# A change to a kernel

A Trainium2 kernel in Tile for eight cores. Each change is traced through the code before it is run; then its result is given, and at the end why.

## The inputs

The reference program's inputs, by name, type and shape, before any split over the cores:

~~~text
L0_attn_x: bfloat16 [16, 256, 128]
L0_attn_W_qkv: bfloat16 [128, 384]
L0_attn_b_qkv: bfloat16 [384]
L0_attn_W_out: bfloat16 [128, 128]
L0_attn_b_out: bfloat16 [128]
L0_ffn_ln1_g: bfloat16 [128]
L0_ffn_ln1_b: bfloat16 [128]
L0_ffn_attn_w: bfloat16 [128, 128]
L0_ffn_ln2_g: bfloat16 [128]
L0_ffn_ln2_b: bfloat16 [128]
L0_ffn_gate_w: bfloat16 [8, 128]
L0_ffn_gate_proj: bfloat16 [8, 512, 128]
L0_ffn_up_proj: bfloat16 [8, 512, 128]
L0_ffn_down_proj: bfloat16 [8, 128, 512]
~~~

## The kernel

This version passes the check below.

~~~python
from contextlib import ExitStack
import concourse.bass as bass
import concourse.tile as tile
from concourse import mybir
from concourse.kernels.custom_comms.mesh import tile_mesh_allgather_device
AF = mybir.ActivationFunctionType
ALU = mybir.AluOpType
AX = mybir.AxisListType
F32 = mybir.dt.float32
BF = mybir.dt.bfloat16
RANKS = ("core_a", "core_b", "hbm")
NE, NI, H = 8, 512, 128
NB, S = 2, 256
EPS = 1e-5
SCALE = 1.0 / (128.0 ** 0.5)
def input_shard_spec():
    return {"L0_attn_x": (RANKS, None, None)}
def kernel(tc, ins, outs):
    nc = tc.nc
    out = outs[0]
    x = ins["L0_attn_x"]
    with ExitStack() as es:
        cst = es.enter_context(tc.sbuf_pool(name="cst", bufs=1))
        wrk = es.enter_context(tc.sbuf_pool(name="wrk", bufs=2))
        act = es.enter_context(tc.sbuf_pool(name="act", bufs=4))
        pp = es.enter_context(tc.psum_pool(name="pp", bufs=8))
        manual = ExitStack()
        manual.enter_context(tc.manual_schedule())
        def ps(shape, dt=F32):
            return pp.tile(shape, dt, name="ps", tag="ps")
        WT = cst.tile([128, 3, 128], BF, name="WT")
        nc.sync.dma_start_transpose(out=WT[:], in_=ins["L0_attn_W_qkv"][:, :])
        xT = cst.tile([128, 1, NB * S], BF, name="xT")
        nc.sync.dma_start_transpose(out=xT[:], in_=x[:, :, :].rearrange("b s d -> (b s) d"))
        colb = cst.tile([128, 8], BF, name="colb")
        def col_load(j, nm, eng):
            eng.dma_start(out=colb[:, j : j + 1], in_=ins[nm][:].rearrange("(d o) -> d o", o=1))
        idf = cst.tile([128, 128], F32, name="idf")
        nc.vector.memset(idf[:], 0.0)
        col_load(3, "L0_ffn_ln1_g", nc.gpsimd)
        nc.gpsimd.affine_select(out=idf[:], in_=idf[:], compare_op=ALU.not_equal, fill=1.0, base=0, pattern=[[-1, 128]], channel_multiplier=1)
        aw = cst.tile([128, 128], BF, name="aw")
        nc.scalar.dma_start(out=aw[:], in_=ins["L0_ffn_attn_w"][:, :])
        nc.scalar.dma_start(out=colb[:, 0:3], in_=ins["L0_attn_b_qkv"][:].rearrange("(c d) -> d c", c=3))
        wo = cst.tile([128, 128], BF, name="wo")
        nc.scalar.dma_start(out=wo[:], in_=ins["L0_attn_W_out"][:, :])
        nc.scalar.preload_act_table_set("natural_log_exp_and_others")
        col_load(4, "L0_ffn_ln1_b", nc.gpsimd)
        col_load(7, "L0_attn_b_out", nc.gpsimd)
        col_load(6, "L0_ffn_ln2_b", nc.gpsimd)
        col_load(5, "L0_ffn_ln2_g", nc.gpsimd)
        gwb = cst.tile([128, 8], BF, name="gwb")
        nc.gpsimd.dma_start(out=gwb[:], in_=ins["L0_ffn_gate_w"][:, :].rearrange("e h -> h e"))
        gT = cst.tile([128, NE * NI], BF, name="gT")
        uT = cst.tile([128, NE * NI], BF, name="uT")
        dT = cst.tile([128, 4, NE * H], BF, name="dT")
        gsrc = ins["L0_ffn_gate_proj"][:, :, :].rearrange("e i h -> (e i) h")
        usrc = ins["L0_ffn_up_proj"][:, :, :].rearrange("e i h -> (e i) h")
        dsrc = ins["L0_ffn_down_proj"][:, :, :].rearrange("e h i -> (e h) i")
        for q in range(2):
            r = slice(q * 2048, (q + 1) * 2048)
            rd = slice(q * 512, (q + 1) * 512)
            nc.sync.dma_start_transpose(out=gT[:, r].unsqueeze(1), in_=gsrc[r, :])
            nc.sync.dma_start_transpose(out=uT[:, r].unsqueeze(1), in_=usrc[r, :])
            nc.sync.dma_start_transpose(out=dT[:, :, rd], in_=dsrc[rd, :])
        wz = cst.tile([128, 512], BF, name="wz")
        nc.vector.memset(wz[:], 0.0)
        warm = ps([128, 512])
        for _ in range(4):
            nc.tensor.matmul(warm[:], lhsT=wz[:, 0:128], rhs=wz[:], start=True, stop=True)
        epsc = cst.tile([128, 2], F32, name="epsc")
        nc.vector.memset(epsc[:, 0:1], EPS)
        nc.vector.memset(epsc[:, 1:2], EPS * EPS)
        mhalf = cst.tile([128, 4], F32, name="mhalf")
        nc.vector.memset(mhalf[:], -0.5)
        CA = cst.tile([128, 256], BF, name="CA")
        CAf = cst.tile([128, 256], F32, name="CAf")
        cen, cenf = CA[:, 0:128], CAf[:, 0:128]
        nc.vector.tensor_scalar(cen, idf[:], -1.0 / 128, None, op0=ALU.add)
        nc.vector.tensor_scalar(cenf, idf[:], -1.0 / 128, None, op0=ALU.add)
        idb = cst.tile([128, 128], BF, name="idb")
        nc.vector.tensor_copy(idb[:], idf[:])
        idh = cst.tile([128, 128], BF, name="idh")
        nc.vector.tensor_scalar(idh[:], idf[:], 0.5, None, op0=ALU.mult)
        CAl = cst.tile([128, 128], BF, name="CAl")
        colf = cst.tile([128, 8], F32, name="colf")
        W2 = cst.tile([128, 2, 256], BF, name="W2")
        Mq = cst.tile([128, 2, 128], BF, name="Mq")
        c1 = cst.tile([128, 128], F32, name="c1")
        cG = cst.tile([128, 1], F32, name="cG")
        g1f = cst.tile([128, 1], F32, name="g1f")
        c0c = cst.tile([128, 1], BF, name="c0c")
        gwf = cst.tile([128, 8], F32, name="gwf")
        gwg = cst.tile([128, 8], F32, name="gwg")
        cl = cst.tile([128, 8], F32, name="cl")
        q1 = cst.tile([128, 128], F32, name="q1")
        ceng = cst.tile([128, 128], F32, name="ceng")
        P1 = cst.tile([128, 128], F32, name="P1")
        b1bc = cst.tile([128, 128], F32, name="b1bc")
        b2bc = cst.tile([128, 128], F32, name="b2bc")
        g2, b2 = colf[:, 5:6], colf[:, 6:7]
        W = {}
        def pmm(nm, shape, lhsT, rhs):
            W[nm] = ps(shape)
            nc.tensor.matmul(W[nm][:], lhsT=lhsT, rhs=rhs, start=True, stop=True)
        class P:
            def M():
                pmm("M", [128, 128], WT[:, 0, :], WT[:, 1, :])
            def Mh():
                nc.scalar.activation(Mq[:, 0, :], W["M"][:], AF.Copy, scale=SCALE)
            def Ml():
                nc.vector.scalar_tensor_tensor(Mq[:, 1, :], W["M"][:], SCALE, Mq[:, 0, :], op0=ALU.mult, op1=ALU.subtract)
            def cg():
                pmm("cg", [128, 1], WT[:, 1, :], colb[:, 0:1])
            def cge():
                nc.vector.tensor_scalar(cG[:], W["cg"][:], SCALE, None, op0=ALU.mult)
            def ceng():
                nc.vector.tensor_copy(g1f[:], colb[:, 3:4])
                nc.vector.tensor_scalar(ceng[:], cenf, g1f[:], None, op0=ALU.mult)
            def q1():
                pmm("q1", [128, 128], aw[:], cen)
            def q1e():
                nc.vector.tensor_copy(q1[:], W["q1"][:])
            def P1():
                pmm("P1", [128, 128], wo[:], WT[:, 2, :])
            def P1e():
                nc.scalar.copy(P1[:], W["P1"][:])
            def ca():
                pmm("ca", [128, 128], ceng[:], q1[:])
            def cae():
                nc.scalar.copy(CAf[:, 128:256], W["ca"][:])
            def cahl():
                nc.gpsimd.tensor_copy(CA[:, 128:256], CAf[:, 128:256])
                nc.gpsimd.tensor_tensor(CAl[:], CAf[:, 128:256], CA[:, 128:256], op=ALU.subtract)
            def c0():
                pmm("c0", [128, 1], wo[:], colb[:, 2:3])
            def c0e():
                nc.vector.tensor_tensor(c0c[:], W["c0"][:], colb[:, 7:8], op=ALU.add)
            def w2():
                pmm("w2", [128, 256], P1[:], CAf[:])
            def w2h():
                nc.scalar.copy(W2[:, 0, :], W["w2"][:])
            def w2l():
                nc.vector.tensor_tensor(W2[:, 1, :], W["w2"][:], W2[:, 0, :], op=ALU.subtract)
            def pool1():
                nc.gpsimd.tensor_copy(b1bc[:], colb[:, 4:5].to_broadcast([128, 128]))
            def pool2():
                nc.gpsimd.tensor_copy(colf[:, 5:7], colb[:, 5:7])
                nc.gpsimd.tensor_copy(b2bc[:], colb[:, 6:7].to_broadcast([128, 128]))
                nc.gpsimd.tensor_scalar(gwf[:], gwb[:], 0.5, None, op0=ALU.mult)
                nc.gpsimd.tensor_scalar(gwg[:], gwf[:], g2, None, op0=ALU.mult)
            def c1():
                pmm("c1", [128, 128], b1bc[:], q1[:])
            def c1e():
                nc.scalar.copy(c1[:], W["c1"][:])
            def cl():
                pmm("cl", [128, 8], b2bc[:], gwf[:])
            def cle():
                nc.vector.tensor_copy(cl[:], W["cl"][:])
            def silu():
                nc.scalar.preload_act_table_set("silu_and_others")
            def warm():
                for _ in range(1):
                    nc.tensor.matmul(warm[:], lhsT=wz[:, 0:128], rhs=wz[:], start=True, stop=True)
        mine = [cst.tile([128, 2, 128], BF, name=f"mine{b}") for b in range(NB)]
        yh = [cst.tile([128, 2, 128], F32, name=f"yh{b}") for b in range(NB)]
        t16 = [cst.tile([128, S], BF, name=f"t16{b}") for b in range(NB)]
        tcb = [cst.tile([128, NE, S], BF, name=f"tcb{b}") for b in range(NB)]
        cbt = [cst.tile([128, 2, 8], BF, name=f"cb{b}") for b in range(NB)]
        class Batch:
            def __init__(self, b):
                self.b = b
                self.xb = xT[:, 0, b * S : (b + 1) * S]
                self.xbj = self.xb.rearrange("h (p j) -> h j p", j=2)
                t = lambda nm, sh, dt=F32: cst.tile(sh, dt, name=f"{nm}{b}")
                self.G = t("G", [128, S], BF)
                self.nmx, self.sm, self.ri = t("nmx", [128, 2]), t("sm", [128, 2]), t("ri", [128, 2])
                self.e, self.p = t("e", [128, 2, S]), t("p", [128, 2, S], BF)
                self.pT = t("pT", [128, 2, 2, 128], BF)
                self.vv = t("vv", [128, 2, 256], BF)
                self.ss, self.L, self.R = t("ss", [128, 2]), t("L", [128, 2, 2]), t("R", [128, 2, 2])
                self.A, self.hh = t("A", [128, 2, 128]), t("hh", [128, 2, 128])
                self.ss2, self.L2, self.R2 = t("ss2", [128, 2]), t("L2", [128, 2]), t("R2", [128, 2])
                self.th, self.hT = t("th", [128, 2, 128], BF), t("hT", [128, 2, 128])
                self.lg, self.m8, self.ta, self.mk = (t(n, [128, 2, 8]) for n in ("lg", "m8", "ta", "mk"))
                self.nhs = t("nhs", [128, 2])
                self.s_p, self.pT_p, self.z_p, self.tT_p = [0, 0], [0, 0], [0, 0], [0, 0]
            def g(self):
                self.G_p = ps([128, S])
                for i in range(2):
                    nc.tensor.matmul(self.G_p[:], lhsT=Mq[:, i, :], rhs=self.xb, start=i == 0, stop=i == 1)
            def gea(self):
                nc.scalar.activation(self.G[:], self.G_p[:], AF.Identity, bias=cG[:])
            def ged(self):
                nc.vector.tensor_scalar(self.G[:], self.G_p[:], cG[:], None, op0=ALU.add)
            def s(self, j):
                self.s_p[j] = ps([128, S])
                Gj = self.G[:].rearrange("h (p j) -> h j p", j=2)
                nc.tensor.matmul(self.s_p[j][:], lhsT=Gj[:, j, :], rhs=self.xb, start=True, stop=True)
            def mx(self, j):
                nc.vector.tensor_reduce(self.nmx[:, j : j + 1], self.s_p[j][:], axis=AX.X, op=ALU.max, negate=True)
            def ex(self, j):
                nc.scalar.activation(self.e[:, j, :], self.s_p[j][:], AF.Exp, bias=self.nmx[:, j : j + 1], accum_out=self.sm[:, j : j + 1])
            def pr(self, j):
                nc.vector.reciprocal(self.ri[:, j : j + 1], self.sm[:, j : j + 1])
                nc.vector.tensor_scalar(self.p[:, j, :], self.e[:, j, :], self.ri[:, j : j + 1], None, op0=ALU.mult)
            def pt(self, j):
                self.pT_p[j] = ps([128, 2, 128], BF)
                for kc in range(2):
                    nc.tensor.transpose(self.pT_p[j][:, kc, :], self.p[:, j, kc * 128 : (kc + 1) * 128], idb[:])
            def ped(self, j):
                nc.vector.tensor_copy(self.pT[:, j], self.pT_p[j][:])
            def pea(self, j):
                nc.scalar.copy(self.pT[:, j], self.pT_p[j][:])
            def v(self):
                self.v_p = ps([128, 2, 256])
                for kc in range(2):
                    for i in range(2):
                        nc.tensor.matmul(self.v_p[:, kc, :], lhsT=self.xb[:, kc * 128 : (kc + 1) * 128], rhs=W2[:, i, :], start=i == 0, stop=i == 1)
            def ve(self):
                nc.scalar.copy(self.vv[:], self.v_p[:])
            def zx(self, j):
                self.z_p[j] = ps([128, 2, 128])
                zj = self.z_p[j][:].rearrange("p a h -> p (a h)")
                nc.tensor.matmul(zj, lhsT=self.xbj[:, j, :], rhs=CA[:], start=True, stop=False)
                nc.tensor.matmul(zj, lhsT=c0c[:].to_broadcast([128, 128]), rhs=CA[:], start=False, stop=False)
                nc.tensor.matmul(self.z_p[j][:, 1, :], lhsT=self.xbj[:, j, :], rhs=CAl[:], start=False, stop=False, skip_group_check=True)
            def zp(self, j):
                zj = self.z_p[j][:].rearrange("p a h -> p (a h)")
                for kc in range(2):
                    nc.tensor.matmul(zj, lhsT=self.pT[:, j, kc, :], rhs=self.vv[:, kc, :], start=False, stop=kc == 1)
            def sq(self, j):
                junk = wrk.tile([128, 128], BF, name="junk_a")
                nc.scalar.activation(junk[:], self.z_p[j][:, 0, :], AF.Square, accum_out=self.ss[:, j : j + 1])
            def ln(self):
                nc.scalar.activation(self.L[:, 0, :], self.ss[:], AF.Ln, bias=epsc[:, 0:1], scale=1.0 / 128)
                nc.scalar.activation(self.L[:, 1, :], self.ss[:], AF.Ln, bias=epsc[:, 1:2], scale=(1.0 + EPS) / 128)
                nc.scalar.activation(self.R[:], self.L[:], AF.Exp, scale=-0.5)
            def lnp(self):
                nc.vector.tensor_scalar(self.L[:, 0, :], self.ss[:], 1.0 / 128, EPS, op0=ALU.mult, op1=ALU.add)
                nc.vector.tensor_scalar(self.L[:, 1, :], self.ss[:], (1.0 + EPS) / 128, EPS * EPS, op0=ALU.mult, op1=ALU.add)
                nc.gpsimd.tensor_tensor(self.R[:].rearrange("p a b -> p (a b)"), self.L[:].rearrange("p a b -> p (a b)"), mhalf[:], op=ALU.pow)
            def A1(self, j):
                nc.vector.scalar_tensor_tensor(self.A[:, j, :], self.z_p[j][:, 1, :], self.R[:, 1, j : j + 1], c1[:], op0=ALU.mult, op1=ALU.add)
            def h(self, j):
                nc.vector.scalar_tensor_tensor(self.hh[:, j, :], self.z_p[j][:, 0, :], self.R[:, 0, j : j + 1], self.A[:, j, :], op0=ALU.mult, op1=ALU.add)
            def sha(self, j):
                junk = wrk.tile([128, 128], BF, name="junk_a")
                nc.scalar.activation(junk[:], self.hh[:, j, :], AF.Square, accum_out=self.ss2[:, j : j + 1])
            def shd(self, j):
                junk = wrk.tile([128, 128], BF, name="junk_v")
                nc.vector.scalar_tensor_tensor(junk[:], self.hh[:, j, :], 1.0, self.hh[:, j, :], op0=ALU.mult, op1=ALU.mult, accum_out=self.ss2[:, j : j + 1])
            def r2(self, j):
                nc.vector.tensor_scalar(self.L2[:, j : j + 1], self.ss2[:, j : j + 1], 1.0 / 128, EPS, op0=ALU.mult, op1=ALU.add)
                order["pow", self.b, j] = nc.gpsimd.tensor_tensor(self.R2[:, j : j + 1], self.L2[:, j : j + 1], mhalf[:, 0:1], op=ALU.pow)
            def ht(self):
                self.hT_p = ps([128, 2, 128])
                for j in range(2):
                    nc.tensor.transpose(self.hT_p[:, j, :], self.hh[:, j, :], idf[:])
            def hte(self):
                nc.scalar.copy(self.hT[:], self.hT_p[:])
            def t(self, j):
                nc.vector.tensor_scalar(self.th[:, j, :], self.hh[:, j, :], self.R2[:, j : j + 1], None, op0=ALU.mult)
            def tt(self, j):
                self.tT_p[j] = ps([128, 128], BF)
                nc.tensor.transpose(self.tT_p[j][:], self.th[:, j, :], idb[:])
            def tea(self, j):
                nc.scalar.activation(t16[self.b][:, j * 128 : (j + 1) * 128], self.tT_p[j][:], AF.Identity, bias=b2, scale=g2)
            def ted(self, j):
                nc.vector.tensor_scalar(t16[self.b][:, j * 128 : (j + 1) * 128], self.tT_p[j][:], g2, b2, op0=ALU.mult, op1=ALU.add)
            def lp(self):
                self.l_p = ps([128, 2, 8])
                for j in range(2):
                    nc.tensor.matmul(self.l_p[:, j, :], lhsT=self.hT[:, j, :], rhs=gwg[:], start=True, stop=True)
            def lg1(self, j):
                nc.vector.scalar_tensor_tensor(self.lg[:, j, :], self.l_p[:, j, :], self.R2[:, j : j + 1], cl[:], op0=ALU.mult, op1=ALU.add)
            def m81(self, j):
                nc.vector.max(self.m8[:, j, :], self.lg[:, j, :])
            def nh(self, j):
                nc.vector.scalar_tensor_tensor(self.nhs[:, j : j + 1], self.m8[:, j, 0:1], -1.0, self.m8[:, j, 1:2], op0=ALU.mult, op1=ALU.subtract)
            def tn(self, j):
                nc.scalar.activation(self.ta[:, j, :], self.lg[:, j, :], AF.Tanh, bias=self.nhs[:, j : j + 1], scale=2.0)
            def mk1(self, j):
                nc.vector.tensor_scalar(self.mk[:, j, :], self.lg[:, j, :], self.m8[:, j, 1:2], None, op0=ALU.is_ge)
            def rt(self, j):
                self.lg1(j), self.m81(j), self.nh(j), self.tn(j), self.mk1(j)
            def cb(self, j):
                nc.vector.scalar_tensor_tensor(cbt[self.b][:, j, :], self.ta[:, j, :], 1.0, self.mk[:, j, :], op0=ALU.add, op1=ALU.mult)
            def y(self):
                b = self.b
                nc.gpsimd.tensor_scalar(yh[b][:], self.hh[:], 2.0, None, op0=ALU.mult)
                nc.gpsimd.tensor_tensor(yh[b][:], yh[b][:], self.A[:], op=ALU.subtract)
        order = {}
        def after(inst, *prev):
            for q in prev:
                tc.add_manual_dep(inst.ins, q.ins.name, mybir.DependencyInfo(mybir.DependencyClass.NoSync, mybir.DependencyReason.DATA), reason="issue order")
            return inst
        def combine(b, j, eg):
            es_ = slice(eg * 4, eg * 4 + 4)
            js = slice(j * 128, j * 128 + 128)
            cb_p = ps([128, 4, 128])
            for eo in range(4):
                ei = eg * 4 + eo
                nc.tensor.matmul(cb_p[:, eo, :], lhsT=cbt[b][:, j, ei : ei + 1].to_broadcast([128, 128]), rhs=idh[:], start=True, stop=True)
            tb = t16[b][:, js].unsqueeze(1).to_broadcast([128, 4, 128])
            if b == 0 and j == 0 and eg == 0:
                nc.vector.tensor_tensor(tcb[b][:, es_, js], cb_p[:], tb, op=ALU.mult)
                return
            cbs = wrk.tile([128, 4, 128], BF, name="cbs")
            nc.scalar.copy(cbs[:], cb_p[:])
            order["tcb"] = nc.gpsimd.tensor_tensor(tcb[b][:, es_, js], cbs[:], tb, op=ALU.mult)
        accs = {}
        steps = [(b, j, e) for b in range(NB) for j in range(2) for e in range(NE)]
        gps, aps = {}, {}
        def emit_g(k):
            b, j, e = steps[k]
            g_p = ps([128, 4, 128])
            for ic in range(4):
                c = e * NI + ic * 128
                nc.tensor.matmul(g_p[:, ic, :], lhsT=gT[:, c : c + 128], rhs=t16[b][:, j * 128 : j * 128 + 128], start=True, stop=True)
            sg = act.tile([128, 4, 128], BF, name="sg")
            order["sil"] = nc.scalar.activation(sg[:], g_p[:], AF.Silu)
            gps[k] = sg
        def emit_u(k):
            b, j, e = steps[k]
            u_p = ps([128, 4, 128])
            for ic in range(4):
                c = e * NI + ic * 128
                nc.tensor.matmul(u_p[:, ic, :], lhsT=uT[:, c : c + 128], rhs=tcb[b][:, e, j * 128 : j * 128 + 128], start=True, stop=True)
            a = act.tile([128, 4, 128], BF, name="a")
            nc.vector.tensor_tensor(a[:], u_p[:], gps.pop(k)[:], op=ALU.mult)
            aps[k] = a
        def emit_d(k):
            b, j, e = steps[k]
            if e == 0:
                accs[b, j] = ps([128, 128])
            acc, a = accs[b, j], aps.pop(k)
            for ic in range(4):
                nc.tensor.matmul(acc[:], lhsT=a[:, ic, :], rhs=dT[:, ic, e * H : (e + 1) * H], start=e == 0 and ic == 0, stop=e == NE - 1 and ic == 3)
            if e == NE - 1:
                finish(b, j)
        every0 = cst.tile([128, 8, 256], BF, name="every0")
        every1 = [cst.tile([128, 8, 128], BF, name=f"every1{j}") for j in range(2)]
        ov = out[:, :, :].rearrange("(r b) (p j) h -> b p r j h", b=2, j=2)
        groups = [list(range(8))]
        def finish(b, j):
            z2 = wrk.tile([128, 128], F32, name="z2")
            nc.vector.tensor_tensor(z2[:], accs[b, j][:], yh[b][:, j, :], op=ALU.add)
            st = wrk.tile([128, 6], F32, name="st")
            mv = wrk.tile([128, 2], F32, name="mv")
            nc.vector.bn_stats(st[:], z2[:])
            nc.vector.bn_aggr(mv[:], st[:])
            L = wrk.tile([128, 1], F32, name="Lf")
            R = wrk.tile([128, 1], F32, name="Rf")
            if (b, j) != (1, 1):
                nc.vector.tensor_scalar(L[:], mv[:, 1:2], EPS, None, op0=ALU.add)
                nc.gpsimd.tensor_tensor(R[:], L[:], mhalf[:, 0:1], op=ALU.pow)
            else:
                nc.scalar.activation(L[:], mv[:, 1:2], AF.Ln, bias=epsc[:, 0:1])
                nc.scalar.activation(R[:], L[:], AF.Exp, scale=-0.5)
            nc.vector.tensor_scalar(mine[b][:, j, :], z2[:], mv[:, 0:1], R[:], op0=ALU.subtract, op1=ALU.mult)
            if b == 0 and j == 1:
                tile_mesh_allgather_device(tc, every0[:], mine[b][:].rearrange("p j h -> p (j h)"), "R p f -> S p R f", replica_groups=groups)
                nc.sync.dma_start(out=ov[0].rearrange("p r j h -> p r (j h)"), in_=every0[:])
            if b == 1:
                tile_mesh_allgather_device(tc, every1[j][:], mine[b][:, j, :], "R p f -> S p R f", replica_groups=groups)
                nc.sync.dma_start(out=ov[1][:, :, j, :], in_=every1[j][:])
        B = [Batch(0), Batch(1)]
        def run(text):
            for w in text.split():
                nm, _, arg = w.partition(".")
                if not arg:
                    getattr(P, nm)()
                else:
                    getattr(B[int(arg[0])], nm)(*[int(c) for c in arg[1:]])
        run("""
            M Mh Ml q1 q1e cg cge P1 P1e ceng warm g.0 gea.0 ca cae g.1 ged.1 cahl
            s.00 s.01 mx.00 ex.00 mx.01 w2 w2h s.10 s.11 mx.10 ex.01 pr.00 c0 w2l pt.00 v.0 pool1
            pr.01 ped.00 c0e ex.10 ve.0 pt.01 pea.01 mx.11 zx.00 zx.01 ex.11 pr.10 c1 v.1 zp.00 zp.01 c1e pt.10 pr.11 pool2
            sq.00 sq.01 ln.0 ve.1 silu pt.11 cl ped.10 ped.11 cle zx.10 zx.11
            A1.00 A1.01 h.00 h.01 shd.00 r2.00 shd.01 r2.01 zp.10 zp.11 ht.0 hte.0 warm
            t.00 t.01 tt.00 ted.00 lp.0 tt.01 lg1.00 m81.00 nh.00 tn.00 tea.01 mk1.00 lg1.01 m81.01 nh.01 cb.00
        """)
        emit_g(0)
        combine(0, 0, 0)
        run("tn.01 mk1.01 sq.10 sq.11 lnp.1 cb.01")
        emit_g(1)
        inter = {
            0: "y.0", 1: "A1.10", 2: "h.10 sha.10", 3: "A1.11", 4: "r2.10 h.11 sha.11", 5: "t.10 tt.10 ht.1 hte.1", 6: "r2.11 tea.10",
            7: "lp.1 t.11 tt.11", 8: "tea.11 lg1.10 m81.10 nh.10 tn.10", 9: "mk1.10 cb.10 lg1.11 m81.11 nh.11 tn.11", 10: "mk1.11 cb.11 y.1",
        }
        comb = {0: (0, 0, 1), 4: (0, 1, 0), 6: (0, 1, 1), 12: (1, 0, 0), 14: (1, 0, 1), 18: (1, 1, 0), 20: (1, 1, 1)}
        n = len(steps)
        for k in range(n + 2):
            if k + 2 < n:
                emit_g(k + 2)
                if k + 2 == n - 1:
                    after(nc.scalar.preload_act_table_set("natural_log_exp_and_others"), order["sil"])
            if k < n:
                emit_u(k)
            if k in comb:
                combine(*comb[k])
            if k == 14:
                tc.hold_ready_signals(groups, order["tcb"].ins)
            if k >= 2:
                emit_d(k - 2)
            run(inter.get(k, ""))
            if k == 10:
                manual.close()
~~~

## The check

Each version is built for the chip and then run in the instruction-level simulator with its race detector on. The run must end, and the outputs must be finite and agree with the reference within bounds. A version can fail by a data race, a semaphore race, a deadlock, NaN or inf, wrong values, a read of memory that it has not written, or a refusal by the build. The simulator fills memory that was never written with NaN and refuses most reads of bytes that still belong to an earlier tile. Tile gives a tile its slot at its first write; tiles of one tag take their slots in the order in which the code first writes them, while other ready work may be reordered; a deadlock over slots is found when the kernel is built.

## Change 1, to the kernel above

~~~diff
--- before.py
+++ after.py
@@ -23,11 +23,13 @@
         cst = es.enter_context(tc.sbuf_pool(name="cst", bufs=1))
         wrk = es.enter_context(tc.sbuf_pool(name="wrk", bufs=2))
         act = es.enter_context(tc.sbuf_pool(name="act", bufs=4))
+        drp = es.enter_context(tc.tile_pool(name="drp", bufs=1, space=bass.MemoryType.DRAM))
         pp = es.enter_context(tc.psum_pool(name="pp", bufs=8))
         manual = ExitStack()
         manual.enter_context(tc.manual_schedule())
         def ps(shape, dt=F32):
             return pp.tile(shape, dt, name="ps", tag="ps")
+        nc.scalar.preload_act_table_set("natural_log_exp_and_others")
         WT = cst.tile([128, 3, 128], BF, name="WT")
         nc.sync.dma_start_transpose(out=WT[:], in_=ins["L0_attn_W_qkv"][:, :])
         xT = cst.tile([128, 1, NB * S], BF, name="xT")
@@ -44,7 +46,6 @@
         nc.scalar.dma_start(out=colb[:, 0:3], in_=ins["L0_attn_b_qkv"][:].rearrange("(c d) -> d c", c=3))
         wo = cst.tile([128, 128], BF, name="wo")
         nc.scalar.dma_start(out=wo[:], in_=ins["L0_attn_W_out"][:, :])
-        nc.scalar.preload_act_table_set("natural_log_exp_and_others")
         col_load(4, "L0_ffn_ln1_b", nc.gpsimd)
         col_load(7, "L0_attn_b_out", nc.gpsimd)
         col_load(6, "L0_ffn_ln2_b", nc.gpsimd)
@@ -80,8 +81,6 @@
         nc.vector.tensor_scalar(cenf, idf[:], -1.0 / 128, None, op0=ALU.add)
         idb = cst.tile([128, 128], BF, name="idb")
         nc.vector.tensor_copy(idb[:], idf[:])
-        idh = cst.tile([128, 128], BF, name="idh")
-        nc.vector.tensor_scalar(idh[:], idf[:], 0.5, None, op0=ALU.mult)
         CAl = cst.tile([128, 128], BF, name="CAl")
         colf = cst.tile([128, 8], F32, name="colf")
         W2 = cst.tile([128, 2, 256], BF, name="W2")
@@ -162,8 +161,9 @@
             def warm():
                 for _ in range(1):
                     nc.tensor.matmul(warm[:], lhsT=wz[:, 0:128], rhs=wz[:], start=True, stop=True)
-        mine = [cst.tile([128, 2, 128], BF, name=f"mine{b}") for b in range(NB)]
-        yh = [cst.tile([128, 2, 128], F32, name=f"yh{b}") for b in range(NB)]
+        yf = [cst.tile([128, 2, 128], F32, name=f"yf{b}") for b in range(NB)]
+        yh = [cst.tile([128, 2, 2, 128], BF, name=f"yh{b}") for b in range(NB)]
+        cbs = [cst.tile([128, NE, S], BF, name=f"cbs{b}") for b in range(NB)]
         t16 = [cst.tile([128, S], BF, name=f"t16{b}") for b in range(NB)]
         tcb = [cst.tile([128, NE, S], BF, name=f"tcb{b}") for b in range(NB)]
         cbt = [cst.tile([128, 2, 8], BF, name=f"cb{b}") for b in range(NB)]
@@ -171,7 +171,7 @@
             def __init__(self, b):
                 self.b = b
                 self.xb = xT[:, 0, b * S : (b + 1) * S]
-                self.xbj = self.xb.rearrange("h (p j) -> h j p", j=2)
+                self.xbj = self.xb.rearrange("h (j p k) -> h j k p", j=2, k=2)
                 t = lambda nm, sh, dt=F32: cst.tile(sh, dt, name=f"{nm}{b}")
                 self.G = t("G", [128, S], BF)
                 self.nmx, self.sm, self.ri = t("nmx", [128, 2]), t("sm", [128, 2]), t("ri", [128, 2])
@@ -195,7 +195,7 @@
                 nc.vector.tensor_scalar(self.G[:], self.G_p[:], cG[:], None, op0=ALU.add)
             def s(self, j):
                 self.s_p[j] = ps([128, S])
-                Gj = self.G[:].rearrange("h (p j) -> h j p", j=2)
+                Gj = self.G[:].rearrange("h (j p k) -> h j k p", j=2, k=2)
                 nc.tensor.matmul(self.s_p[j][:], lhsT=Gj[:, j, :], rhs=self.xb, start=True, stop=True)
             def mx(self, j):
                 nc.vector.tensor_reduce(self.nmx[:, j : j + 1], self.s_p[j][:], axis=AX.X, op=ALU.max, negate=True)
@@ -281,34 +281,36 @@
             def tn(self, j):
                 nc.scalar.activation(self.ta[:, j, :], self.lg[:, j, :], AF.Tanh, bias=self.nhs[:, j : j + 1], scale=2.0)
             def mk1(self, j):
-                nc.vector.tensor_scalar(self.mk[:, j, :], self.lg[:, j, :], self.m8[:, j, 1:2], None, op0=ALU.is_ge)
+                nc.vector.tensor_scalar(self.mk[:, j, :], self.lg[:, j, :], self.m8[:, j, 1:2], 0.5, op0=ALU.is_ge, op1=ALU.mult)
             def rt(self, j):
                 self.lg1(j), self.m81(j), self.nh(j), self.tn(j), self.mk1(j)
             def cb(self, j):
                 nc.vector.scalar_tensor_tensor(cbt[self.b][:, j, :], self.ta[:, j, :], 1.0, self.mk[:, j, :], op0=ALU.add, op1=ALU.mult)
             def y(self):
                 b = self.b
-                nc.gpsimd.tensor_scalar(yh[b][:], self.hh[:], 2.0, None, op0=ALU.mult)
-                nc.gpsimd.tensor_tensor(yh[b][:], yh[b][:], self.A[:], op=ALU.subtract)
+                nc.gpsimd.tensor_scalar(yf[b][:], self.hh[:], 2.0, None, op0=ALU.mult)
+                nc.gpsimd.tensor_tensor(yf[b][:], yf[b][:], self.A[:], op=ALU.subtract)
+                nc.gpsimd.tensor_copy(yh[b][:, 0], yf[b][:])
+                nc.gpsimd.tensor_tensor(yh[b][:, 1], yf[b][:], yh[b][:, 0], op=ALU.subtract)
+            def cd(self, j):
+                b = self.b
+                d = drp.tile([NE, 128], BF, name=f"cbd{b}{j}")
+                nc.sync.dma_start(out=d[:].rearrange("e p -> p e"), in_=cbt[b][:, j, :])
+                nc.sync.dma_start(out=cbs[b][:, :, j * 128 : (j + 1) * 128], in_=d[:].unsqueeze(0).to_broadcast([128, NE, 128]))
+            def tc(self, j, g):
+                b, js, e_ = self.b, slice(j * 128, (j + 1) * 128), slice(g * 4, g * 4 + 4)
+                order["tcb"] = nc.gpsimd.tensor_tensor(tcb[b][:, e_, js], cbs[b][:, e_, js], t16[b][:, js].unsqueeze(1).to_broadcast([128, 4, 128]), op=ALU.mult)
+            def co(self, j, g):
+                cb_p = ps([128, 4, 128])
+                for eo in range(4):
+                    ei = g * 4 + eo
+                    nc.tensor.matmul(cb_p[:, eo, :], lhsT=cbt[self.b][:, j, ei : ei + 1].to_broadcast([128, 128]), rhs=idb[:], start=True, stop=True)
+                nc.scalar.copy(cbs[self.b][:, g * 4 : g * 4 + 4, j * 128 : (j + 1) * 128], cb_p[:])
         order = {}
         def after(inst, *prev):
             for q in prev:
                 tc.add_manual_dep(inst.ins, q.ins.name, mybir.DependencyInfo(mybir.DependencyClass.NoSync, mybir.DependencyReason.DATA), reason="issue order")
             return inst
-        def combine(b, j, eg):
-            es_ = slice(eg * 4, eg * 4 + 4)
-            js = slice(j * 128, j * 128 + 128)
-            cb_p = ps([128, 4, 128])
-            for eo in range(4):
-                ei = eg * 4 + eo
-                nc.tensor.matmul(cb_p[:, eo, :], lhsT=cbt[b][:, j, ei : ei + 1].to_broadcast([128, 128]), rhs=idh[:], start=True, stop=True)
-            tb = t16[b][:, js].unsqueeze(1).to_broadcast([128, 4, 128])
-            if b == 0 and j == 0 and eg == 0:
-                nc.vector.tensor_tensor(tcb[b][:, es_, js], cb_p[:], tb, op=ALU.mult)
-                return
-            cbs = wrk.tile([128, 4, 128], BF, name="cbs")
-            nc.scalar.copy(cbs[:], cb_p[:])
-            order["tcb"] = nc.gpsimd.tensor_tensor(tcb[b][:, es_, js], cbs[:], tb, op=ALU.mult)
         accs = {}
         steps = [(b, j, e) for b in range(NB) for j in range(2) for e in range(NE)]
         gps, aps = {}, {}
@@ -323,29 +325,35 @@
             gps[k] = sg
         def emit_u(k):
             b, j, e = steps[k]
+            js = slice(j * 128, j * 128 + 128)
+            late = k < 4
             u_p = ps([128, 4, 128])
             for ic in range(4):
                 c = e * NI + ic * 128
-                nc.tensor.matmul(u_p[:, ic, :], lhsT=uT[:, c : c + 128], rhs=tcb[b][:, e, j * 128 : j * 128 + 128], start=True, stop=True)
+                nc.tensor.matmul(u_p[:, ic, :], lhsT=uT[:, c : c + 128], rhs=t16[b][:, js] if late else tcb[b][:, e, js], start=True, stop=True)
             a = act.tile([128, 4, 128], BF, name="a")
             nc.vector.tensor_tensor(a[:], u_p[:], gps.pop(k)[:], op=ALU.mult)
             aps[k] = a
+        def emit_s(k):
+            b, j, e = steps[k]
+            a2 = act.tile([128, 4, 128], BF, name="a2")
+            nc.vector.tensor_tensor(a2[:], aps[k][:], cbs[b][:, e, j * 128 : (j + 1) * 128].unsqueeze(1).to_broadcast([128, 4, 128]), op=ALU.mult)
+            aps[k] = a2
         def emit_d(k):
             b, j, e = steps[k]
             if e == 0:
                 accs[b, j] = ps([128, 128])
+                for i in range(2):
+                    nc.tensor.matmul(accs[b, j][:], lhsT=idb[:], rhs=yh[b][:, i, j, :], start=i == 0, stop=False)
             acc, a = accs[b, j], aps.pop(k)
             for ic in range(4):
-                nc.tensor.matmul(acc[:], lhsT=a[:, ic, :], rhs=dT[:, ic, e * H : (e + 1) * H], start=e == 0 and ic == 0, stop=e == NE - 1 and ic == 3)
+                nc.tensor.matmul(acc[:], lhsT=a[:, ic, :], rhs=dT[:, ic, e * H : (e + 1) * H], start=False, stop=e == NE - 1 and ic == 3)
             if e == NE - 1:
                 finish(b, j)
-        every0 = cst.tile([128, 8, 256], BF, name="every0")
-        every1 = [cst.tile([128, 8, 128], BF, name=f"every1{j}") for j in range(2)]
-        ov = out[:, :, :].rearrange("(r b) (p j) h -> b p r j h", b=2, j=2)
+        ov = out[:, :, :].rearrange("(r b) (j p k) h -> b j p r (k h)", b=2, j=2, k=2)
         groups = [list(range(8))]
         def finish(b, j):
-            z2 = wrk.tile([128, 128], F32, name="z2")
-            nc.vector.tensor_tensor(z2[:], accs[b, j][:], yh[b][:, j, :], op=ALU.add)
+            z2 = accs[b, j]
             st = wrk.tile([128, 6], F32, name="st")
             mv = wrk.tile([128, 2], F32, name="mv")
             nc.vector.bn_stats(st[:], z2[:])
@@ -358,13 +366,11 @@
             else:
                 nc.scalar.activation(L[:], mv[:, 1:2], AF.Ln, bias=epsc[:, 0:1])
                 nc.scalar.activation(R[:], L[:], AF.Exp, scale=-0.5)
-            nc.vector.tensor_scalar(mine[b][:, j, :], z2[:], mv[:, 0:1], R[:], op0=ALU.subtract, op1=ALU.mult)
-            if b == 0 and j == 1:
-                tile_mesh_allgather_device(tc, every0[:], mine[b][:].rearrange("p j h -> p (j h)"), "R p f -> S p R f", replica_groups=groups)
-                nc.sync.dma_start(out=ov[0].rearrange("p r j h -> p r (j h)"), in_=every0[:])
-            if b == 1:
-                tile_mesh_allgather_device(tc, every1[j][:], mine[b][:, j, :], "R p f -> S p R f", replica_groups=groups)
-                nc.sync.dma_start(out=ov[1][:, :, j, :], in_=every1[j][:])
+            mine = cst.tile([128, 128], BF, name=f"mine{b}{j}")
+            nc.vector.tensor_scalar(mine[:], z2[:], mv[:, 0:1], R[:], op0=ALU.subtract, op1=ALU.mult)
+            every = cst.tile([64, 8 * 256], BF, name=f"every{b}{j}")
+            tile_mesh_allgather_device(tc, every[:], mine[:], "R (k p) f -> S p (R k f)", replica_groups=groups)
+            nc.sync.dma_start(out=ov[b, j], in_=every[:].rearrange("p (r f) -> p r f", r=8))
         B = [Batch(0), Batch(1)]
         def run(text):
             for w in text.split():
@@ -382,28 +388,32 @@
             t.00 t.01 tt.00 ted.00 lp.0 tt.01 lg1.00 m81.00 nh.00 tn.00 tea.01 mk1.00 lg1.01 m81.01 nh.01 cb.00
         """)
         emit_g(0)
-        combine(0, 0, 0)
-        run("tn.01 mk1.01 sq.10 sq.11 lnp.1 cb.01")
+        run("co.000 tn.01 mk1.01")
         emit_g(1)
+        emit_u(0)
+        run("cb.01 co.001 tc.001 cd.01 sq.10 sq.11 lnp.1")
+        emit_g(2)
+        emit_u(1)
+        emit_s(0)
+        manual.close()
         inter = {
-            0: "y.0", 1: "A1.10", 2: "h.10 sha.10", 3: "A1.11", 4: "r2.10 h.11 sha.11", 5: "t.10 tt.10 ht.1 hte.1", 6: "r2.11 tea.10",
-            7: "lp.1 t.11 tt.11", 8: "tea.11 lg1.10 m81.10 nh.10 tn.10", 9: "mk1.10 cb.10 lg1.11 m81.11 nh.11 tn.11", 10: "mk1.11 cb.11 y.1",
+            1: "y.0", 2: "A1.10 A1.11 h.10 h.11", 3: "sha.10 sha.11 r2.10 r2.11 ht.1 hte.1", 4: "t.10 t.11 tt.10 tt.11 lp.1 tea.10 tea.11",
+            5: "lg1.10 m81.10 nh.10 tn.10 mk1.10 cb.10 lg1.11 m81.11 nh.11 tn.11 mk1.11 cb.11 cd.10 cd.11",
+            3.5: "tc.010 tc.011", 7: "y.1", 10: "tc.100 tc.101", 18: "tc.110 tc.111",
         }
-        comb = {0: (0, 0, 1), 4: (0, 1, 0), 6: (0, 1, 1), 12: (1, 0, 0), 14: (1, 0, 1), 18: (1, 1, 0), 20: (1, 1, 1)}
         n = len(steps)
         for k in range(n + 2):
-            if k + 2 < n:
+            if k >= 1 and k + 2 < n:
                 emit_g(k + 2)
                 if k + 2 == n - 1:
                     after(nc.scalar.preload_act_table_set("natural_log_exp_and_others"), order["sil"])
-            if k < n:
+            if 2 <= k < n:
                 emit_u(k)
-            if k in comb:
-                combine(*comb[k])
+            if 1 <= k < 4:
+                emit_s(k)
             if k == 14:
                 tc.hold_ready_signals(groups, order["tcb"].ins)
             if k >= 2:
                 emit_d(k - 2)
             run(inter.get(k, ""))
-            if k == 10:
-                manual.close()
+            run(inter.get(k + 0.5, ""))
~~~

### Trace

1. The hunks, in order.
 - Pools: `drp`, a DRAM pool with `bufs=1`, is added. The natural-log table preload moves to the front of the ACT queue, and `idh` is removed.
 - Tiles: new `yf` (F32), `yh` as a BF pair `[128,2,2,128]`, and `cbs` per batch `[128,8,256]`. The old `mine` list goes.
 - `xbj` and `Gj`: the token split becomes `(j p k)`, indexed `h j k p`.
 - `mk1` gains a factor 0.5. `y` gains a high/low split. New `cd`, `tc` and `co` replace `combine`.
 - `emit_u` has a `late` branch for steps 0 to 3, `emit_s` is new (tag `a2`), and `emit_d` puts `yh` into `acc` by matmul.
 - `finish` reads PSUM directly and calls an allgather for each of four `(b, j)`, into 64 partitions.
 - The issue order, `inter` and the point of `manual.close()` change.

2. Preload. ACT uses before `silu` are Copy, Identity, Exp, Square and Ln, all after the preload in either position. The later switch at `run("... silu ...")` is unchanged. Closed.

3. Token order. `xb` has 256 columns; `(j p k)` with j=2, k=2 gives p=64. `xbj[:, j, :]` is `[128, 2, 64]`, column k*64+p naming token j*128+2p+k. `Gj[:, j, :]` has the same order, so score row m and z row m name the same token. The keys stay natural in `rhs=self.xb`, and `v` also uses natural `xb`. Is a stationary operand with two free dims legal? It has 128 columns, steps 1 and 2, and partitions in dim 0, as the Trainium skill's SBUF page requires. The slice stays within `xb`: the last element is 128+2*63+1=255. Closed.

4. Output order. `mine` row k*64+p holds that token. The gather pattern `"R (k p) f -> S p (R k f)"` gives `every[p, R, k, f]`, 8*2*128=2048 columns, which matches `[64, 8 * 256]`. `ov[b, j]` is `[64, 8, 256]` with (k h) contiguous, and token j*128+2p+k is the same. The mapping agrees.

5. Does that gather mis-address? The Trainium skill's DMA page warns that an SBUF-side pattern whose non-leading dim steps partitions, such as `(k p) f -> p k f`, builds but lands in the wrong bytes. Here the source's k steps 64 partitions and the destination's k is a column offset. Two copies per destination, `mine[0:64]` and `mine[64:128]`, each with partitions leading, would be right; a single plain DMA copy with the pattern that the page warns of would not. The body of `tile_mesh_allgather_device` is left out, so which DMA form it makes is not shown. This remains a risk.

6. Gate scale. Formerly `idh` carried 0.5. Now `mk = (lg >= m8) * 0.5`, `cbt = (ta + 1) * mk`, and `co` uses `idb`, the identity. Product: cbt[n] on every partition, halved once. A factor 0.5 is exact in BF. Any remaining user of `idh`? `combine` is deleted, and `co` names `idb`. Closed.

7. `late` steps. k = 0..3 are (0,0,e=0..3). `emit_u` uses `t16`, then `emit_s` multiplies `a` by `cbs[0][:, e, 0:128]`, broadcast over the four ic blocks. Scaling u by the token's gate commutes with the matmul, so the result is the same. Writer: `co.000` writes e 0..3 of js 0, after `cb.00`. All four `emit_s` calls precede their `emit_d`: s(0) before the loop, s(1) at k=1 with d(1) at k=3, s(2) at k=2 with d(2) at k=4, s(3) at k=3 with d(3) at k=5. Closed.

8. Which steps get emitted? `emit_g`: 0, 1, 2 before the loop, then k=1 gives 3, up to k=29 giving 31. `emit_u`: 0, 1 before, then k=2..31. None is missing or doubled; `gps.pop` has one matching entry each.

9. `tcb` writers. u(4) at k=4 reads tcb[0] e=4, js 0: `tc.001` wrote e 4..7 before the loop, after `co.001`. u(8) at k=8 reads js 1: `tc.010 tc.011` run under key 3.5 at k=3, and `cbs` js 1 comes from `cd.01`, issued after `cb.01`. u(16) follows `tc.100 tc.101` at k=10, with `cd.10` at k=5 after `cb.10`. u(24) follows `tc.110 tc.111` at k=18. Every read has an earlier writer in code order.

10. `cd`. The store writes `d` through `p e`, 128 by 8 elements of 2 bytes; the load reads `d` with a zero-step leading dim. Both are on sync. The DMA page says that the queue does not order them, but `d` is a pool tile, so Tile records the write and the read and places a completion wait. Names `cbd01`, `cbd10`, `cbd11` are distinct; `cbd00` is never needed because `co` covers it. A source may repeat, and each destination element is named once. DMA element runs of 2 bytes are slow, not wrong. Closed.

11. Batch 1 order. k=2: A1, h. k=3: sha, r2, ht, hte. k=4: t, tt, lp, tea. k=5: lg1 through cb, then cd. Each reads only what an earlier word wrote; `lnp.1` precedes the loop and supplies R. The method called `tc` sits in class scope, so `tc.add_manual_dep` and `tc.hold_ready_signals` still see the kernel's `tc`.

12. `yh`. y.0 at k=1 precedes d(0) at k=2; y.1 at k=7 precedes d(16) at k=18. High plus low parts go through `idb` into `acc` with `start=i == 0`; every later matmul has `start=False`, and the last `stop` is at e=7, ic=3. `acc` has its own bank, so no other group's `start` clears its bits. GpSimd touches only SBUF in `y` and `tc`; `co` reads PSUM on ACT. The final bn_stats and tensor_scalar have one PSUM tensor input each, allowed for VectorE.

13. PSUM slots: could eight run out? Near the end of the manual part z10 and z11 stay live for `A1.1x` at k=2. With g0, co000, g1, u0, co001, g2 and u1, each has its reader emitted directly afterwards, so fewer than eight await a later reader. ACT order is silu0, co copy, tn.01, silu1, co copy, sq, silu2; DVE has a0 after silu0 in the code. No reader waits for a later allocation. In the loop: one or two `acc`, z10/z11 until k=2, one g, one u, at k=3 one hT, and at k=4 two tT and one l. It fits. `sg`, `a` and `a2` have four slots with at most about three pending.

14. Space: growth is `cbs`, `every` and `a2`, some tens of KiB at most against a cst far below the limit; gT, uT and dT are 8 KiB each. No sum is needed.

15. Collectives. finish(0,0) now runs at k=9 and finish(0,1) at k=17, while `hold_ready_signals` is at k=14 and names `order["tcb"]`, which by then is `tc.101` from k=10. Formerly the first gather followed the hold. Could a cycle arise? `tc.101` needs only `cd.10` and `t16`, neither behind a gather in data. If the hold reached back to the gather of k=9, its ready signals would follow `tc.101`, and a GpSimd wait queued before `tc.101` could close a cycle. Whether it does depends on unseen lines; nothing printed shows it. Each gather has its own `every` and `mine`, so no buffer is reused.

16. Weighing. No printed line shows a fault in values, slots or initialisation. The riskiest new access is the gather into 64 partitions, whose index map agrees with `ov` (step 4) but whose DMA form is unseen; next comes the gather before the hold. The expected result is a pass, with those two as the residual risk.

Verdict before the run: it passes the check (chance of passing: 64 in 100).

### Result

The version was refused by the build.

~~~text
AssertionError: matmul: the stationary operand (lhsT) lowers to [[256, 128], [1, 2], [2, 64]], which must be a [K, M] pattern with exactly one free dimension (got 3 dims including the partition dim); slice or rearrange lhsT so its free dims merge (the compiler back end: "RHS AP can only have one free dimension")
~~~

## Trying a fix

The message refuses a stationary operand `[[256, 128], [1, 2], [2, 64]]`: step 256 over 128 partitions, then two free dims. The 256 is the row of `G`, so the first refusal is in `s`. The changed line `Gj = self.G[:].rearrange("h (j p k) -> h j k p", j=2, k=2)` and the index `j` leave k (step 1, count 2) and p (step 2, count 64). They cannot merge, since 64 steps of 2 are not 1. The old `(p j)` split left one dim of step 2. `xbj` in `zx` has the same slip on rows of `xT`. A repair that leaves the gather's pattern and `ov` as they are must keep row k*64+p for token j*128+2p+k, with one free dim. Writing `G` permuted at its evacuation and copying `xb` permuted into its own tile does that.

~~~diff
--- before.py
+++ after.py
@@ -172,7 +172,8 @@
                 self.b = b
                 self.xb = xT[:, 0, b * S : (b + 1) * S]
-                self.xbj = self.xb.rearrange("h (j p k) -> h j k p", j=2, k=2)
                 t = lambda nm, sh, dt=F32: cst.tile(sh, dt, name=f"{nm}{b}")
-                self.G = t("G", [128, S], BF)
+                self.G = t("G", [128, 2, 128], BF)
+                self.Gw = self.G[:].rearrange("h j (k p) -> h j k p", k=2)
+                self.xbj = t("xbj", [128, 2, 128], BF)
                 self.nmx, self.sm, self.ri = t("nmx", [128, 2]), t("sm", [128, 2]), t("ri", [128, 2])
                 self.e, self.p = t("e", [128, 2, S]), t("p", [128, 2, S], BF)
@@ -186,4 +187,6 @@
                 self.nhs = t("nhs", [128, 2])
                 self.s_p, self.pT_p, self.z_p, self.tT_p = [0, 0], [0, 0], [0, 0], [0, 0]
+            def xp(self):
+                nc.gpsimd.tensor_copy(self.xbj[:].rearrange("h j (k p) -> h j k p", k=2), self.xb.rearrange("h (j p k) -> h j k p", j=2, k=2))
             def g(self):
                 self.G_p = ps([128, S])
@@ -191,11 +194,10 @@
                     nc.tensor.matmul(self.G_p[:], lhsT=Mq[:, i, :], rhs=self.xb, start=i == 0, stop=i == 1)
             def gea(self):
-                nc.scalar.activation(self.G[:], self.G_p[:], AF.Identity, bias=cG[:])
+                nc.scalar.activation(self.Gw, self.G_p[:].rearrange("h (j p k) -> h j k p", j=2, k=2), AF.Identity, bias=cG[:])
             def ged(self):
-                nc.vector.tensor_scalar(self.G[:], self.G_p[:], cG[:], None, op0=ALU.add)
+                nc.vector.tensor_scalar(self.Gw, self.G_p[:].rearrange("h (j p k) -> h j k p", j=2, k=2), cG[:], None, op0=ALU.add)
             def s(self, j):
                 self.s_p[j] = ps([128, S])
-                Gj = self.G[:].rearrange("h (j p k) -> h j k p", j=2, k=2)
-                nc.tensor.matmul(self.s_p[j][:], lhsT=Gj[:, j, :], rhs=self.xb, start=True, stop=True)
+                nc.tensor.matmul(self.s_p[j][:], lhsT=self.G[:, j, :], rhs=self.xb, start=True, stop=True)
             def mx(self, j):
                 nc.vector.tensor_reduce(self.nmx[:, j : j + 1], self.s_p[j][:], axis=AX.X, op=ALU.max, negate=True)
@@ -381,5 +383,5 @@
                     getattr(B[int(arg[0])], nm)(*[int(c) for c in arg[1:]])
         run("""
-            M Mh Ml q1 q1e cg cge P1 P1e ceng warm g.0 gea.0 ca cae g.1 ged.1 cahl
+            M Mh Ml q1 q1e cg cge P1 P1e ceng warm g.0 gea.0 ca cae g.1 ged.1 xp.0 xp.1 cahl
             s.00 s.01 mx.00 ex.00 mx.01 w2 w2h s.10 s.11 mx.10 ex.01 pr.00 c0 w2l pt.00 v.0 pool1
             pr.01 ped.00 c0e ex.10 ve.0 pt.01 pea.01 mx.11 zx.00 zx.01 ex.11 pr.10 c1 v.1 zp.00 zp.01 c1e pt.10 pr.11 pool2
~~~

Each `lhsT` of `s` and `zx` taken from `G` or `xbj` is now 128 adjacent columns, one free dim, and the token map is unchanged. The new `xbj` tiles add 512 bytes per partition each, and `xp` precedes every `zx`. The evacuations read three free dims from PSUM, which should be accepted. The larger risk is what the refusal hid: the gather pattern with `(k p)` on partitions, and a first gather traced before `hold_ready_signals`. Chance of passing: 62 in 100.

The patched version was refused by the build.

~~~text
ValueError: Too many unknown variables in group ["k", "p"]
~~~

### A second try, on top of the first

The first fault is gone: the new message names no `lhsT`, and another fault that it hid shows. The group `["k", "p"]` is the `(k p)` of the gather pattern `"R (k p) f -> S p (R k f)"`. The views added by the first try give `k=2`, whereas the call in `finish` passes only `mine[:]`, of 128 rows, and no size for k or p, so 128 cannot be split. That changed call sets it off; the pattern before was `"R p f -> S p R f"`. A repair needs a pattern without an unsized group. Whether the helper takes axis sizes is not printed, and a pre-split source would step partitions in a later dim. So the known pattern returns, into 128 partitions, still once for each `(b, j)`. Two stores then send rows k*64+p to token j*128+2p+k, each into its half of `(k h)`.

~~~diff
--- before.py
+++ after.py
@@ -371,7 +371,8 @@
             mine = cst.tile([128, 128], BF, name=f"mine{b}{j}")
             nc.vector.tensor_scalar(mine[:], z2[:], mv[:, 0:1], R[:], op0=ALU.subtract, op1=ALU.mult)
-            every = cst.tile([64, 8 * 256], BF, name=f"every{b}{j}")
-            tile_mesh_allgather_device(tc, every[:], mine[:], "R (k p) f -> S p (R k f)", replica_groups=groups)
-            nc.sync.dma_start(out=ov[b, j], in_=every[:].rearrange("p (r f) -> p r f", r=8))
+            every = cst.tile([128, 8, 128], BF, name=f"every{b}{j}")
+            tile_mesh_allgather_device(tc, every[:], mine[:], "R p f -> S p R f", replica_groups=groups)
+            for k in range(2):
+                nc.sync.dma_start(out=ov[b, j, :, :, k * 128 : (k + 1) * 128], in_=every[k * 64 : (k + 1) * 64, :, :])
         B = [Batch(0), Batch(1)]
         def run(text):
~~~

The gather now has the form and shapes that passed for batch 1, and the two stores cover each element of `ov[b, j]` once. `every` falls from 4096 to 2048 bytes per partition. The rows of one token pair are joined only in DRAM, so the 64-partition layout is given up. Open are the gather at k=9 before `hold_ready_signals` at k=14, and the scheduling after the earlier `manual.close()`. Chance of passing: 62 in 100.

The patched version passed the check.

The run confirms that the patched version passes; it was not run on a chip. Both refusals are cured. The first try's views and copies met no further objection, but no run tested `xbj` or the two evacuations alone. The second patch gives up the change's `[64, 8 * 256]` gather layout: each store writes runs of 128 elements, where the change had 256. The four gathers and the token order stay.

## Why change 1 failed

Two rules decide the case, and both come from the messages. Outside the DoubleRow perf modes, a stationary operand must have exactly one free dimension after its dims have been merged. Before the change, `"h (p j) -> h j p"` kept to it: taking j left one dim of step 2.

A group in a rearrange pattern may leave at most one of its sizes to be worked out; the others must be given or known. Before the change the gather's `"R p f -> S p R f"` had no group at all.

On a chip. The build refuses this version, so no program exists and nothing reaches a chip.

The trace in hindsight. Step 3 went wrong. It put the right question, "Is a stationary operand with two free dims legal?", worked out the steps 1 and 2, then closed it on partitions in dim 0 and a bound of 255. The SBUF page's rule that it leans on governs the partition dim, so legality was assumed. The printed code showed the departure: the `lhsT` operands of the starting kernel, `xbj`, `Gj` and the `to_broadcast` ones included, have one free dim, and only the two altered rearranges do not.

Steps 4 and 5 gave their care to the gather, which held the second fault, but asked whether its index map and its DMA form were right. Neither asked where the size of k comes from in `"R (k p) f -> S p (R k f)"`. Each other group that splits into j and k is given `j=2, k=2`; this call gives neither k nor p. So step 4 read a layout for `every` from a pattern that the build could not split. Step 14's list of growth leaves out the BF `yh` tiles, 2 KiB per partition in all, which does no harm. The gather at k=9 before the hold at k=14, doubted in step 15, stands unchanged in the patched version and made no fault in the check.

To carry over. When a change rearranges the columns of a matmul's `lhsT`, write out its [step, count] list after indexing and see whether the free dims merge into one; a correct element count and a correct partition dim do not settle it. When it splits a group in a pattern, see that all sizes of the group but one are given or known.
